# A change to a kernel

A Trainium2 kernel in raw Bass. Each change is traced through the code before it is run; then its result is given, and at the end why.

## The inputs

The reference program's inputs, by name, type and shape:

~~~text
x: float32 [1250, 1024]
src: int32 [20000]
dst: int32 [20000]
edge_type_8: int32 [20000]
L0_gnn_rms_w: float32 [1024]
L0_gnn_W_down: float32 [1024, 256]
L0_gnn_Wl: float32 [256, 256]
L0_gnn_Wr: float32 [256, 256]
L0_gnn_att: float32 [4, 64]
L0_gnn_W_up: float32 [256, 1024]
L1_gnn_W: float32 [1024, 1024]
L1_gnn_a: float32 [1, 2048]
L2_gnn_weight: float32 [8, 1024, 1024]
L2_gnn_root: float32 [1024, 1024]
L2_gnn_bias: float32 [1024]
L2_gnn_w_gate: float32 [2048, 1024]
L2_gnn_b_gate: float32 [1024]
L3_gnn_W: float32 [1024, 1024]
L3_gnn_b: float32 [1024]
~~~

## The kernel

This version passes the check below. Parts that the changes do not touch are left out, as marked.

~~~python
import concourse.bass as bass
from concourse import mybir
from contextlib import ExitStack
F32 = mybir.dt.float32
F32R = mybir.dt.float32r
F16 = mybir.dt.float16
I32 = mybir.dt.int32
ALU = mybir.AluOpType
ACT = mybir.ActivationFunctionType
AX = mybir.AxisListType
P = 128
N = 1250
D = 1024
E = 20000
NT = -(-N // P)
NP = NT * P
TAIL = N - (NT - 1) * P
KD = D // P
HALF = 512
R = 8
HID, H, DH = 256, 4, 64
HK = HID // P
EP = 125
EC = E // EP
SB = 32
NS = NP // SB
CA = EC + NT
# ... lines 28 to 38 left out
QT = 4
QE = QT * P
# ... lines 41 to 43 left out
REC = 3
XB = 4
LN_EPS = 1e-5
class Phase(ExitStack):
    def __init__(self, nc):
        super().__init__()
        self.nc, self.sems = nc, []
        self.callback(self.clear)
    def sem(self, name):
        self.sems.append(self.nc.alloc_semaphore(name))
        return self.sems[-1]
    def clear(self):
        self.nc.clear_and_free_semaphores(self.sems)
        self.nc.all_engine_barrier()
class Count:
    def __init__(self, sem):
        self.sem, self.n = sem, 0
    def up(self, instruction, by=1):
        instruction.then_inc(self.sem, by)
# ... lines 63 to 77 stand in the diff
        self.lo_ready = sem("lo_ready")
        self.used = sem("used")
        self.h_read = sem("h_read")
    def turn(self, pe, ident, b):
        pe.wait_ge(self.h_ready, b + 1)
        for half in range(2):
            if b >= self.deep:
                pe.wait_ge(self.lo_ready, 2 * (b - self.deep) + half + 1)
            for k in range(4):
                last = self.nc.tensor.transpose(self.ps[2 * (b % self.deep) + half][:, k * P:(k + 1) * P],
                                                self.h[:, b % 2, (4 * half + k) * P:(4 * half + k + 1) * P], ident)
            last.then_inc(self.turned, 1)
    def part_hi(self, act, b):
        for half in range(2):
            act.wait_ge(self.turned, 2 * b + half + 1)
            if b >= 2 and half == 0:
                act.wait_ge(self.used, b - 1)
            self.nc.scalar.activation(self.hi[:, b % 2, 4 * half:4 * half + 4, :].rearrange("p k n -> p (k n)"),
                                      self.ps[2 * (b % self.deep) + half][:, :], ACT.Copy).then_inc(self.hi_ready, 1)
    def part_lo(self, dve, b):
        for half in range(2):
            dve.wait_ge(self.hi_ready, 2 * b + half + 1)
            self.nc.vector.tensor_tensor(self.lo[:, b % 2, 4 * half:4 * half + 4, :].rearrange("p k n -> p (k n)"),
                                         self.ps[2 * (b % self.deep) + half][:, :],
                                         self.hi[:, b % 2, 4 * half:4 * half + 4, :].rearrange("p k n -> p (k n)").bitcast(F32),
                                         ALU.subtract).then_inc(self.lo_ready, 1)
    def product(self, pe, b, w_hi, w_lo, banks, width=D, w_ready=None, between=None):
# ... lines 105 to 117 left out
        last.then_inc(self.used, 1)
        return last
class Norm:
    def __init__(self, nc, sb):
        self.nc = nc
        self.parts, self.mv = sb("parts", [P, NT, 2, 6]), sb("mv", [P, NT, 2])
        self.var, self.std = sb("var", [P, NT]), sb("std", [P, NT])
        self.rstd, self.shift = sb("rstd", [P, NT]), sb("shift", [P, NT])
    def begin(self, ctx, tag):
        self.s_var, self.s_std = ctx.sem(tag + "_var"), ctx.sem(tag + "_std")
        self.s_rstd, self.s_ready = ctx.sem(tag + "_rstd"), ctx.sem(tag + "_norm_ready")
    def tile(self, X, b, link):
        self.nc.vector.bn_stats(self.parts[:, b, 0, :], X[:, b, 0:HALF])
        link(self.nc.vector.bn_stats(self.parts[:, b, 1, :], X[:, b, HALF:D]))
        link(self.nc.vector.bn_aggr(self.mv[:, b, :], self.parts[:, b, :, :].rearrange("p a c -> p (a c)")))
    def vector(self, dve):
        self.nc.vector.tensor_scalar_add(self.var[:, :], self.mv[:, :, 1], LN_EPS).then_inc(self.s_var, 1)
        dve.wait_ge(self.s_std, 1)
        self.nc.vector.reciprocal(self.rstd[:, :], self.std[:, :]).then_inc(self.s_rstd, 1)
# ... lines 137 to 142 stand in the diff
        act.wait_ge(self.s_ready, 1)
def act_h(nc, act, ln, X, s, b):
    if b >= 2:
        act.wait_ge(ln.turned, 2 * (b - 2) + 2)
# ... lines 147 to 157 stand in the diff
        self.hi_out = sem("hi_out")
        self.lo_out = sem("lo_out")
    def load(self, sp, ks=range(KD)):
        for k in ks:
            if k >= self.slots:
                sp.wait_ge(self.lo_out, k - self.slots + 1)
            sp.dma_start(self.stage[:, k % self.slots, :], self.dram[k * P:(k + 1) * P, :]).then_inc(self.loaded[k % self.slots], 16)
    def part_hi(self, act, k):
        act.wait_ge(self.loaded[k % self.slots], 16 * (k // self.slots + 1))
        self.nc.scalar.activation(self.hi[:, k, :], self.stage[:, k % self.slots, :], ACT.Copy).then_inc(self.hi_out, 1)
    def part_lo(self, dve, k):
        dve.wait_ge(self.hi_out, k + 1)
        self.nc.vector.tensor_tensor(self.lo[:, k, :], self.stage[:, k % self.slots, :], self.hi[:, k, :].bitcast(F32),
                                     ALU.subtract).then_inc(self.lo_out, 1)
def row_broadcast(dram_row, width):
    return dram_row.rearrange("(a n) -> a n", a=1).to_broadcast([P, width])
def nodes_phase(nc, a, t, cst, X, ps, keep, st):
    with Phase(nc) as ctx:
        def sb(name, shape, dt=F32):
            return ctx.enter_context(nc.sbuf_tensor("e_" + name, shape, dt))
        def sem(name):
            return ctx.sem("e_" + name)
        ident, tri, along16 = cst["ident"], cst["tri"], cst["along16"]
        ln = LayerNormRelu(ctx, nc, "n0", ps, deep=1)
# ... lines 182 to 204 left out
        base16, first = sb("base16", [P, NS], F16), sb("first", [P, 1])
# ... lines 206 to 210 left out
        RING = 6
# ... lines 212 to 222 left out
        s_x = [sem(f"x_in{i}") for i in range(NT)]
        s_w, s_edges, s_rms = sem("w_in"), sem("edges_in"), sem("rms_in")
# ... lines 225 to 231 left out
        s_chain = sem("v_chain")
# ... lines 233 to 242 left out
        WB = 4
        def puts_by(b, step):
            return 4 * b + step + 1
        block = ctx.enter_context(nc.Block())
        @block.sync
        def _(sp):
# ... lines 249 to 251 left out
            for b in range(NT):
                rows = P if b < NT - 1 else TAIL
# ... lines 254 to 267 left out
        def _(pool):
# ... lines 269 to 276 left out
            for g, cs in enumerate(GROUPS):
                n, r, cut = len(cs), g % RING, slice(cs[0], cs[-1] + 1)
# ... lines 279 to 325 left out
        def _(dve):
            chain = Count(s_chain)
            def link(ins):
                chain.up(ins)
                dve.wait_ge(s_chain, chain.n)
# ... lines 331 to 361 left out
                nc.vector.tensor_scalar(keep["last"][:, :], ps[1][:, 65:65 + NS], -1.0, None, ALU.add)
# ... lines 363 to 370 left out
            def rank(g):
                n = (min(3 * g + 3, NS) - 3 * g) * CA
                dve.wait_ge(s_where, g + 1)
                ins = nc.vector.tensor_tensor((acc if g == 0 else prod)[:, 0:n], ps[2 + g % WB][:, 0:n],
# ... lines 375 to 433 left out
            def put(g):
                cs, r = GROUPS[g], g % RING
                n, cut = len(cs), slice(cs[0], cs[-1] + 1)
# ... lines 437 to 460 left out
            for b in range(NT):
                dve.wait_ge(s_x[b], 16)
                st.tile(X, b, link)
# ... lines 464 to 619 left out
def softmax_phase(nc, a, t, cst, ps, keep):
    with Phase(nc) as ctx:
        def sb(name, shape, dt=F32):
            return ctx.enter_context(nc.sbuf_tensor("m_" + name, shape, dt))
        def sem(name):
            return ctx.sem("m_" + name)
        ident, ident16 = cst["ident"], cst["ident16"]
        lsrc, bqs, rst, oh, att, hist = (keep[n] for n in ("lsrc", "bqs", "rst", "oh", "att", "hist"))
        mask = sb("mask", [P, LS, SB], BF16)
        NG, NX, NO, EARLY = 8, 4, 4, 16
# ... lines 630 to 633 left out
        raw, lg, spread = sb("raw", [P, 4 * H]), sb("lg", [P, 4 * H]), sb("spread", [P, 2, 4, H, SB])
        run, top = sb("run", [P, 1 + LS]), sb("top", [P, 4])
# ... lines 636 to 639 left out
        s_rep, s_oht, s_z, s_min = sem("one_hots_turned"), sem("one_hots_out"), sem("targets_spread"), sem("least_taken")
        s_lg, s_v, s_run, s_exp = sem("logits_spread"), sem("logits_turned"), sem("running_max"), sem("exp_done")
        s_pt, s_pto, s_e, s_eo = sem("p_turned"), sem("p_out"), sem("sums_done"), sem("sums_out")
        s_d, s_f, s_scan = sem("rescale_logs"), sem("rescales"), sem("joined")
        s_chain = sem("v_chain")
        rep, zb, vb, pb, eb = ps[0], (ps[1], ps[2]), (ps[3], ps[4]), ps[5], (ps[6], ps[7])
        block = ctx.enter_context(nc.Block())
# ... lines 647 to 702 left out
            def link(ins):
                chain.up(ins)
                dve.wait_ge(s_chain, chain.n)
# ... lines 706 to 800 left out
def up_phase(nc, a, t, cst, X, ps, keep, st):
    with Phase(nc) as ctx:
        def sb(name, shape, dt=F32):
            return ctx.enter_context(nc.sbuf_tensor("u_" + name, shape, dt))
        def sem(name):
            return ctx.sem("u_" + name)
        ident, along16 = cst["ident"], cst["along16"]
        lsrc, bqs, dls, last, hist = keep["lsrc"], keep["bqs"], keep["dls"], keep["last"], keep["hist"]
        NR = 3
# ... lines 810 to 819 left out
        s_w, s_whi, s_wlo, s_tab, s_tab_g = sem("wu_in"), sem("wu_hi_out"), sem("wu_lo_out"), sem("tab_in"), sem("tab_in_g")
        s_norm, s_aT, s_hi, s_lo, s_up, s_xadd = sem("agg_normed"), sem("agg_turned"), sem("agg_hi"), sem("agg_lo"), sem("up_done"), sem("x_added")
        s_one, s_cmm, s_cout = sem("one_hots"), sem("counted"), sem("counts_copied")
        s_out = [sem(f"pairs_out{r}") for r in range(NR)]
        s_chain, s_iota = sem("v_chain"), sem("iota")
        block = ctx.enter_context(nc.Block())
# ... lines 826 to 842 left out
        def _(pool):
            nc.gpsimd.iota(row_i[:, :], pattern=[[1, 1]], base=0, channel_multiplier=1).then_inc(s_iota, 1)
            for s in range(MINE, NS):
                n = nc.gpsimd.value_load(last[0:1, s:s + 1], min_val=0, max_val=LS - 1)
                pool.dma_start(tab[:, s, :], hist[:, bass.ds(n, 1), :].rearrange("p n d -> p (n d)")).then_inc(s_tab_g, 16)
# ... lines 848 to 869 left out
            def link(ins):
                chain.up(ins)
                dve.wait_ge(s_chain, chain.n)
# ... lines 873 to 957 left out
def product_phase(nc, a, t, cst, X, ps, st, tag, weight, finish, keep, new_norm=True):
    with Phase(nc) as ctx:
        ln = LayerNormRelu(ctx, nc, tag, ps, deep=1)
# ... lines 961 to 966 left out
        CHUNKS, HN, WIDE = P // 2, LS // 2, 2 * CW
        CUTS = [(0, CW), (CW, CW)]
        GROUPS = [(c, j) for c in range(CHUNKS) for j in range(len(CUTS))]
        c_in = ctx.enter_context(nc.sbuf_tensor(tag + "_c_in", [P, 3, 2, WIDE], F16))
# ... lines 971 to 973 left out
        block = ctx.enter_context(nc.Block())
# ... lines 975 to 995 left out
        def _(pool):
            f.gpsimd(pool)
# ... lines 998 to 1063 left out
    def __init__(self, nc, ctx, ln, done, ps, X):
        self.nc, self.ln, self.done, self.ps, self.X = nc, ln, done, ps, X
        self.make(ctx)
# ... lines 1067 to 1076 left out
    def scalar(self, act, b):
        pass
    def vector(self, dve, b):
        pass
    def vector_end(self, dve):
        pass
def attention_phase(nc, a, t, cst, X, ps, st, h1, al, ar, keep):
    a_row = a["L1_gnn_a"].rearrange("a n -> (a n)")
    class F(Finish):
        def make(self, ctx):
            def sem(name):
                return ctx.sem("a_" + name)
            self.vec = ctx.enter_context(nc.sbuf_tensor("a_vec", [P, 2 * D], F32))
            self.prod = ctx.enter_context(nc.sbuf_tensor("a_prod", [P, D], F32))
# ... lines 1091 to 1095 left out
        def scalar(self, act, b):
            act.wait_ge(self.ln.used, b + 1)
            for n in range(2):
                last = nc.scalar.activation(h1[:, b, n * HALF:(n + 1) * HALF], self.bank(b, n)[:, :], ACT.Copy)
            last.then_inc(self.done, 1)
# ... lines 1101 to 1117 left out
def neighbour_phase(nc, a, t, cst, X, ps, st, h1, al, ar, dinv, keep):
    with Phase(nc) as ctx:
        def sb(name, shape, dt=F32):
            return ctx.enter_context(nc.sbuf_tensor("q_" + name, shape, dt))
        def sem(name):
            return ctx.sem("q_" + name)
        ident, ones = cst["ident"], cst["ones"]
# ... lines 1125 to 1141 left out
        s_chain, s_u, s_ex, s_pr = sem("v_chain"), sem("u_ready"), sem("ex_ready"), sem("p_ready")
        s_phi, s_plo, s_hhi, s_hlo = sem("p_hi_out"), sem("p_lo_out"), sem("h1_hi_out"), sem("h1_lo_out")
        s_agg, s_neg, s_en, s_x, s_out = sem("agg_done"), sem("neg_ready"), sem("exp_ready"), sem("x_ready"), sem("x_out")
        s_bank, s_listed = sem("banks_read"), sem("listed")
        block = ctx.enter_context(nc.Block())
# ... lines 1147 to 1165 left out
        def _(pool):
            list_puts(nc, pool, t, keep, s_listed, range(PUTS_A1, EC))
# ... lines 1168 to 1209 left out
            def link(ins):
                chain.up(ins)
                dve.wait_ge(s_chain, chain.n)
# ... lines 1213 to 1275 left out
        def _(pe):
# ... lines 1277 to 1286 left out
            for b in range(NT):
# ... lines 1288 to 1292 left out
                for k in range(NT):
# ... lines 1294 to 1298 left out
                    hi, lo = p_hi[:, b % 2, k, :], p_lo[:, b % 2, k, :]
# ... lines 1300 to 1306 left out
def relations_phase(nc, a, t, cst, X, ps, st, keep):
    with Phase(nc) as ctx:
        def sb(name, shape, dt=F32):
            return ctx.enter_context(nc.sbuf_tensor("r_" + name, shape, dt))
        def sem(name):
            return ctx.sem("r_" + name)
        ident, along, bq = cst["ident"], cst["along"], keep["bq"]
# ... lines 1314 to 1317 left out
        WS, YB, GB, CB, HB = 4, 3, 2 * QT, 2, 6
# ... lines 1319 to 1329 left out
        stage = sb("stage", [P, WS, HALF])
        w_hi, w_lo = sb("w_hi", [P, KD, HALF], F32R), sb("w_lo", [P, KD, HALF], F32R)
# ... lines 1332 to 1336 left out
        oh, bias = early[:, :].rearrange("p (u e) -> p u e", e=QE), early[:, :].bitcast(F32)
# ... lines 1338 to 1342 left out
        s_h, s_turned, s_hi, s_lo, s_h2out = sem("h_ready"), sem("h_turned"), sem("hT_hi"), sem("hT_lo"), sem("h2_out")
        s_w, s_whi, s_wlo, s_wfree = [sem(f"w_in{i}") for i in range(WS)], sem("w_hi_out"), sem("w_lo_out"), sem("w_used")
        s_prod, s_yev, s_dev, s_yout = sem("products"), sem("y_copied"), sem("u_or_z_read"), [sem(f"y_out{i}") for i in range(YB)]
        s_meta, s_split, s_bias, s_u0 = sem("list_in"), sem("list_split"), sem("gate_bias_in"), sem("bias_in")
        s_chain = sem("v_chain")
# ... lines 1348 to 1350 left out
        block = ctx.enter_context(nc.Block())
# ... lines 1352 to 1417 left out
        def _(act):
# ... lines 1419 to 1425 left out
            def w_part(n):
                act.wait_ge(s_w[n % WS], 16 * (n // WS + 1))
                if n >= KD:
                    act.wait_ge(s_wfree, n - KD + 1)
                nc.scalar.activation(w_hi[:, n % KD, :], stage[:, n % WS, :], ACT.Copy).then_inc(s_whi, 1)
# ... lines 1431 to 1470 left out
        def _(dve):
            chain = Count(s_chain)
            def link(ins):
                chain.up(ins)
                dve.wait_ge(s_chain, chain.n)
# ... lines 1476 to 1484 left out
            def w_part(n):
                dve.wait_ge(s_whi, n + 1)
                nc.vector.tensor_tensor(w_lo[:, n % KD, :], stage[:, n % WS, :], w_hi[:, n % KD, :].bitcast(F32), ALU.subtract).then_inc(s_wlo, 1)
            def one_hots(i, u):
                cols = slice(i * QT, (i + 1) * QT)
# ... lines 1490 to 1533 left out
            def read(s):
                w, b = divmod(s, NT)
                cut = slice((w % 2) * HALF, (w % 2 + 1) * HALF)
# ... lines 1537 to 1589 left out
        def _(pe):
            def turn(b):
# ... lines 1592 to 1628 left out
            for s in range(SLOTS):
# ... lines 1630 to 1636 left out
                for k in range(KD):
                    if b == 0:
                        pe.wait_ge(s_wlo, w * KD + k + 1)
                    if w == 0 and k % 4 == 0:
                        pe.wait_ge(s_lo, 2 * b + k // 4 + 1)
                    rows = slice(b * P, (b + 1) * P)
                    nc.tensor.matmul(ps[s % 4][:, :], hT_hi[:, k, rows], w_hi[:, k, :], start=(k == 0), stop=False)
                    nc.tensor.matmul(ps[s % 4][:, :], hT_hi[:, k, rows], w_lo[:, k, :], start=False, stop=False)
                    last = nc.tensor.matmul(ps[s % 4][:, :], hT_lo[:, k, rows], w_hi[:, k, :], start=False, stop=(k == KD - 1))
# ... lines 1646 to 1651 left out
                        count(3 * (s - C0) + k // 4)
                if b == NT - 1:
                    pe.wait_ge(s_wfree, (w + 1) * KD)
                    nc.tensor.sem_inc(s_prod, 1)
                else:
                    last.then_inc(s_prod, 1)
                if 0 <= 3 * (s - C0) + 2 < NQ:
# ... lines 1659 to 1693 stand in the diff
                        w.part_hi(act, k)
                for n in range(2):
                    if b == 0:
                        w.part_hi(act, n)
# ... lines 1698 to 1707 stand in the diff
            def link(ins_):
                chain.up(ins_)
                dve.wait_ge(s_chain, chain.n)
# ... lines 1711 to 1755 stand in the diff
                    turn(b + 1)
                if b >= 2:
                    pe.wait_ge(s_z, b - 1)
                for k in range(KD):
                    if b == 0:
# ... lines 1761 to 1912 stand in the diff
        pads, along_i = ctx.enter_context(nc.sbuf_tensor("cst_pads", [P, LT, REC], I32)), ctx.enter_context(nc.sbuf_tensor("cst_along", [P, P], I32))
        block = ctx.enter_context(nc.Block())
        @block.sync
        def _(sp):
            sp.wait_ge(s_pads, 3)
            sp.dma_start(t["list"].rearrange("(p t) w -> p (t w)", p=P), pads[:, :, :].rearrange("p t w -> p (t w)")).then_inc(s_filled, 16)
            sp.wait_ge(s_filled, 16)
        @block.gpsimd
        def _(pool):
            nc.gpsimd.iota(pads[:, :, :], pattern=[[0, LT], [0, REC]], base=0, channel_multiplier=R).then_inc(s_pads, 1)
            nc.gpsimd.memset(cst["ident"][:, :], 0.0).then_inc(s_set, 1)
# ... lines 1924 to 1935 left out
        def _(dve):
            nc.vector.memset(cst["ones"][:, :], 1.0)
            nc.vector.memset(cst["ones16"][:, :], 1.0)
            dve.wait_ge(s_sel, 2)
            nc.vector.tensor_copy(cst["ident16"][:, :], cst["ident"][:, :])
            nc.vector.tensor_copy(cst["along"][:, :], along_i[:, :])
def gnn_kernel(nc, a, out, stop=None):
    t = {"xl": nc.dram_tensor("t_xl", [NP, XL], F32, kind="Internal").ap(),
         "xr": nc.dram_tensor("t_xr", [NP, 2 * HID], F32, kind="Internal").ap(),
         "list": nc.dram_tensor("t_list", [LT * P, REC], I32, kind="Internal").ap(),
         "inv": nc.dram_tensor("t_inv", [NP * R, 1], F32, kind="Internal").ap(),
         "y0": nc.dram_tensor("t_y0", [NP * R, HALF], F32, kind="Internal").ap(),
         "y1": nc.dram_tensor("t_y1", [NP * R, HALF], F32, kind="Internal").ap(),
         "counts": nc.dram_tensor("t_counts", [NP, NP], F32, kind="Internal").ap(),
         "tiles": nc.dram_tensor("t_tiles", [LS, P * CW], F16, kind="Internal").ap()}
    for n in ("x2", "x3", "h2", "zx"):
        t[n] = nc.dram_tensor("t_" + n, [NP, D], F32, kind="Internal").ap()
    with Phase(nc) as ctx:
        def sb(name, shape, dt=F32):
            return ctx.enter_context(nc.sbuf_tensor(name, shape, dt))
# ... lines 1956 to 1961 stand in the diff
        st = Norm(nc, sb)
        keep = {"bq": sb("bq", [P, NQ], I32), "sel": sb("sel", [P, 2, NS], F16)}
        with nc.sbuf_tensor("rec", [P, EC, REC], I32) as rec, nc.sbuf_tensor("cell", [P, EC], I32) as cell:
            keep["rec"], keep["cell"] = rec, cell
            with ExitStack() as lists:
                def listed(name, shape, dt=F32):
                    return lists.enter_context(nc.sbuf_tensor(name, shape, dt))
# ... lines 1969 to 1971 left out
                keep["dls16"] = listed("dls16", [P, LS], F16)
                keep["oh"], keep["last"] = listed("oh", [P, LS, SB], F16), listed("last", [P, NS], I32)
                nodes_phase(nc, a, t, cst, X, ps, keep, st)
                keep["hist"] = listed("hist", [P, LS, HD])
                softmax_phase(nc, a, t, cst, ps, keep)
                up_phase(nc, a, t, cst, X, ps, keep, st)
            with nc.sbuf_tensor("h1", [P, NT, D], F32) as h1:
# ... lines 1979 to 1987 stand in the diff
    import numpy as _np
    import concourse.bacc as _bacc
    from concourse import mybir as _mybir
    from concourse.bass_utils import run_bass_kernel_spmd as _run
    nc = _bacc.Bacc("TRN2", target_bir_lowering=False, num_devices=1)
    arrays, args = {}, {}
    for name in _INS:
        x = _np.ascontiguousarray(inputs[name])
        arrays[f"in_{name}_dram"] = x
        args[name] = nc.dram_tensor(f"in_{name}_dram", x.shape, _mybir.dt.from_np(x.dtype), kind="ExternalInput").ap()
    out = nc.dram_tensor("out_0_dram", (N, D), _mybir.dt.float32, kind="ExternalOutput").ap()
# ... lines 1999 to 2001 left out
~~~

## The check

Each version is built for the chip and then run in the instruction-level simulator with its race detector on. The run must end, and the outputs must be finite and agree with the reference within bounds. A version can fail by a data race, a semaphore race, a deadlock, NaN or inf, wrong values, a read of memory that it has not written, or a refusal by the build. The simulator fills memory that was never written with NaN and refuses most reads of bytes that still belong to an earlier tile. The race detector takes semaphore waits and drains, with what follows from them, as order. Queue order serves between TensorE's matmuls and transposes, except in the row-tile case below; on another engine it does not order a compute instruction's write after an earlier compute instruction's read, whatever the distance. It also counts as data races, when nothing orders them, two engines on one PSUM bank and 32-partition quadrant, reads included; two matmuls from different row tiles of one tiling mode into one bank and quadrant; and two Pool instructions in which different Q7 cores both read or both write the same 16 partitions, the cores being counted from each operand's start partition. A wait on an engine's compute instruction covers its earlier compute instructions. Most reads of SBUF or PSUM bytes last written under another tensor's name are refused, padding included.

## Change 1, to the kernel above

~~~diff
--- before.py
+++ after.py
@@ -63,15 +63,14 @@
         self.n += by
         return self.n
 class LayerNormRelu:
-    def __init__(self, ctx, nc, tag, ps, deep=2):
+    def __init__(self, ctx, nc, tag, ps, deep=2, bufs=None):
         def sem(name):
             return ctx.sem(f"{tag}_{name}")
         def sb(name, shape, dt):
             return ctx.enter_context(nc.sbuf_tensor(f"{tag}_{name}", shape, dt))
         self.nc, self.ps, self.deep = nc, ps, deep
-        self.h = sb("h", [P, 2, D], F32)
-        self.hi = sb("hi", [P, 2, KD, P], F32R)
-        self.lo = sb("lo", [P, 2, KD, P], F32R)
+        self.h, self.hi, self.lo = bufs if bufs is not None else (
+            sb("h", [P, 2, D], F32), sb("hi", [P, 2, KD, P], F32R), sb("lo", [P, 2, KD, P], F32R))
         self.h_ready = sem("h_ready")
         self.turned = sem("turned")
         self.hi_ready = sem("hi_ready")
@@ -137,6 +136,17 @@
         dve.wait_ge(self.s_rstd, 1)
         self.nc.vector.scalar_tensor_tensor(out=self.shift[:, :], in0=self.mv[:, :, 0], scalar=-1.0, in1=self.rstd[:, :],
                                             op0=ALU.mult, op1=ALU.mult).then_inc(self.s_ready, 1)
+    def part_var(self, cols):
+        self.nc.vector.tensor_scalar_add(self.var[:, cols], self.mv[:, cols, 1], LN_EPS).then_inc(self.s_var, 1)
+    def part_vector(self, dve, cols, i):
+        dve.wait_ge(self.s_std, i + 1)
+        self.nc.vector.reciprocal(self.rstd[:, cols], self.std[:, cols]).then_inc(self.s_rstd, 1)
+        dve.wait_ge(self.s_rstd, i + 1)
+        self.nc.vector.scalar_tensor_tensor(out=self.shift[:, cols], in0=self.mv[:, cols, 0], scalar=-1.0, in1=self.rstd[:, cols],
+                                            op0=ALU.mult, op1=ALU.mult).then_inc(self.s_ready, 1)
+    def part_scalar(self, act, cols, i):
+        act.wait_ge(self.s_var, i + 1)
+        self.nc.scalar.activation(self.std[:, cols], self.var[:, cols], ACT.Sqrt).then_inc(self.s_std, 1)
     def scalar(self, act):
         act.wait_ge(self.s_var, 1)
         self.nc.scalar.activation(self.std[:, :], self.var[:, :], ACT.Sqrt).then_inc(self.s_std, 1)
@@ -147,11 +157,11 @@
     nc.scalar.activation(ln.h[:, b % 2, :], X[:, b, :], ACT.Relu, bias=s.shift[:, b:b + 1],
                          scale=s.rstd[:, b:b + 1]).then_inc(ln.h_ready, 1)
 class Weights:
-    def __init__(self, ctx, nc, tag, dram, width=D, slots=4):
+    def __init__(self, ctx, nc, tag, dram, width=D, slots=4, stage=None):
         def sem(name):
             return ctx.sem(f"{tag}_{name}")
         self.nc, self.dram, self.slots = nc, dram, slots
-        self.stage = ctx.enter_context(nc.sbuf_tensor(f"{tag}_stage", [P, slots, width], F32))
+        self.stage = ctx.enter_context(nc.sbuf_tensor(f"{tag}_stage", [P, slots, width], F32)) if stage is None else stage
         self.hi = ctx.enter_context(nc.sbuf_tensor(f"{tag}_hi", [P, KD, width], F32R))
         self.lo = ctx.enter_context(nc.sbuf_tensor(f"{tag}_lo", [P, KD, width], F32R))
         self.loaded = [sem(f"loaded{i}") for i in range(slots)]
@@ -1659,35 +1669,113 @@
                     count(3 * (s - C0) + 2)
                 for n in quads_at(2 * s + 1):
                     sums(n)
-def gate_phase(nc, a, t, cst, X, ps, st):
+def tail_phase(nc, a, t, cst, X, x_at, ps, st, dinv, out):
     with Phase(nc) as ctx:
         def sb(name, shape, dt=F32):
             return ctx.enter_context(nc.sbuf_tensor("z_" + name, shape, dt))
+        def at_next():
+            return -(-nc.sbuf_base // 32) * 32
+        def placed(name, shape, dt, offset):
+            return nc.alloc_sbuf_tensor_at("z_" + name, shape, dt, offset=offset)
         def sem(name):
             return ctx.sem("z_" + name)
-        w = Weights(ctx, nc, "zw", a["L2_gnn_w_gate"][0:D, :])
+        ident = cst["ident"]
+        st.begin(ctx, "l3s")
+        stage = sb("stage", [P, 4, D])
+        wa_hi, wa_lo = sb("wa_hi", [P, KD, HALF], F32R), sb("wa_lo", [P, KD, HALF], F32R)
+        h = sb("h", [P, 2, D])
         hi, lo = sb("hi", [P, 2, KD, P], F32R), sb("lo", [P, 2, KD, P], F32R)
-        th = sb("th", [P, 2, D])
+        w_at = at_next()
+        w = Weights(ctx, nc, "zw", a["L2_gnn_w_gate"][0:D, :], stage=stage)
+        more_at = at_next()
+        sb("more", [P, 2, D])
+        in_at = at_next()
         ins = {n: sb(n, [P, 2, D]) for n in ("zx", "h2", "x2")}
+        ROW = 4 * D
+        wb_hi, wb_lo = placed("wb_hi", [P, KD, HALF], F32R, w_at), placed("wb_lo", [P, KD, HALF], F32R, w_at + 4 * ROW)
+        y_lo, y_hi = placed("y_lo", [P, NT, D], F32R, more_at - 8 * ROW), placed("y_hi", [P, NT, D], F32R, x_at)
+        v, bias = placed("v", [P, 2, D], F32, in_at), placed("bias", [P, D], F32, in_at + 2 * ROW)
+        c_first = placed("c", [P, 2, NP], F32R, in_at + 3 * ROW)
+        ln = LayerNormRelu(ctx, nc, "l3", ps, bufs=(h, hi, lo))
         arrived = [sem("in0"), sem("in1")]
         s_turn, s_hi, s_lo, s_mm, s_th, s_z, s_x, s_out = (sem(n) for n in (
-            "turned", "hi_out", "lo_out", "product_done", "tanh_ready", "z_ready", "x_ready", "x_out"))
+            "turned", "hi_out", "lo_out", "product_done", "tanh_ready", "z_ready", "x_ready", "x3_out"))
+        s_in, s_wturn, s_whi, s_wlo, s_bias = [sem(f"w_in{o}") for o in range(KD)], sem("w_turned"), sem("w_hi_out"), sem("w_lo_out"), sem("bias_in")
+        s_done, s_v, s_yhi, s_ylo = sem("l_read"), sem("v_ready"), sem("y_hi_out"), sem("y_lo_out")
+        s_c, s_x3 = [sem(f"c_in{k}") for k in range(NT)], [sem("x3_in0"), sem("x3_in1")]
+        s_sums, s_add, s_final = sem("sums_done"), sem("x_added"), sem("out")
         s_chain = sem("v_chain")
+        EARLY, LATE = slice(0, 8), slice(8, NT)
+        def counts(k):
+            if k < 2:
+                return c_first[:, k, :]
+            room = (wa_hi, wa_lo, wb_hi)[(k - 2) // 3]
+            return room[:, :, :].rearrange("p k n -> p (k n)")[:, (k - 2) % 3 * NP:((k - 2) % 3 + 1) * NP]
+        def group(g):
+            if g < KD:
+                o, n, whi, wlo = g // 2, g % 2, wa_hi, wa_lo
+            else:
+                o, n, whi, wlo = 4 + g % 4, (g - KD) // 4, wb_hi, wb_lo
+            where = (slice(None), slice(4 * n, 4 * n + 4), slice(o % 4 * P, (o % 4 + 1) * P))
+            return o, n, whi[where], wlo[where]
+        def w_bank(g):
+            return ps[2 + g % 2] if g < KD else ps[5 + g % 2]
         block = ctx.enter_context(nc.Block())
         @block.sync
         def _(sp):
+            def l_row(o):
+                if o < 4:
+                    sp.wait_ge(w.lo_out, 4 + o + 1)
+                else:
+                    sp.wait_ge(s_wturn, 2 * (o - 4) + 2)
+                sp.dma_start(stage[:, o % 4, :], a["L3_gnn_W"][o * P:(o + 1) * P, :]).then_inc(s_in[o], 16)
             w.load(sp)
             for b in range(NT):
+                if b == 2:
+                    for o in range(4):
+                        l_row(o)
                 if b >= 2:
                     sp.wait_ge(s_x, b - 1)
                 for n in ins:
                     sp.dma_start(ins[n][:, b % 2, :], t[n][b * P:(b + 1) * P, :]).then_inc(arrived[b % 2], 16)
+                if b in (5, 7, 9):
+                    l_row((b + 3) // 2)
+            l_row(7)
             for b in range(NT):
                 sp.wait_ge(s_x, b + 1)
                 sp.dma_start(t["x3"][b * P:(b + 1) * P, :], X[:, b, :]).then_inc(s_out, 16)
+            sp.dma_start(bias[:, :], row_broadcast(a["L3_gnn_b"], D)).then_inc(s_bias, 16)
             sp.wait_ge(s_out, 16 * NT)
+            sp.wait_ge(ln.turned, 2 * NT)
+            for b in range(NT + 1):
+                if b < NT:
+                    if b >= 2:
+                        sp.wait_ge(s_final, 16 * (b - 1))
+                    sp.dma_start(h[:, b % 2, :], t["x3"][b * P:(b + 1) * P, :]).then_inc(s_x3[b % 2], 16)
+                if b >= 1:
+                    q = b - 1
+                    rows = P if q < NT - 1 else TAIL
+                    sp.wait_ge(s_add, q + 1)
+                    sp.dma_start(out[q * P:q * P + rows, :], h[0:rows, q % 2, :]).then_inc(s_final, 16)
+            sp.wait_ge(s_final, 16 * NT)
+        @block.gpsimd
+        def _(pool):
+            for k in range(NT):
+                if k == 0:
+                    pool.wait_ge(s_x, NT)
+                if k == 2:
+                    pool.wait_ge(ln.used, NT)
+                pool.dma_start(counts(k), t["counts"][k * P:(k + 1) * P, :]).then_inc(s_c[k], 16)
         @block.scalar
         def _(act):
+            def w_part(g):
+                act.wait_ge(s_wturn, g + 1)
+                nc.scalar.activation(group(g)[2], w_bank(g)[:, :].rearrange("p (k n) -> p k n", n=P), ACT.Copy).then_inc(s_whi, 1)
+            def y_part(c):
+                act.wait_ge(s_v, c + 1)
+                if c == 0:
+                    act.wait_ge(s_out, 16 * NT)
+                nc.scalar.activation(y_hi[:, c, :], v[:, c % 2, :], ACT.Copy).then_inc(s_yhi, 1)
             for b in range(NT):
                 if b == 1:
                     for k in range(2, KD):
@@ -1698,10 +1786,29 @@
                     act.wait_ge(s_turn, 2 * b + n + 1)
                     if b >= 2 and n == 0:
                         act.wait_ge(s_mm, b - 1)
-                    nc.scalar.activation(hi[:, b % 2, 4 * n:4 * n + 4, :].rearrange("p k n -> p (k n)"), ps[2 * (b % 2) + n][:, :], ACT.Copy).then_inc(s_hi, 1)
+                    nc.scalar.activation(hi[:, b % 2, 4 * n:4 * n + 4, :].rearrange("p k n -> p (k n)"), ps[n][:, :], ACT.Copy).then_inc(s_hi, 1)
+                nc.scalar.activation(X[:, b, :], X[:, b, :], ACT.Tanh).then_inc(s_th, 1)
                 if b >= 2:
-                    act.wait_ge(s_x, b - 1)
-                nc.scalar.activation(th[:, b % 2, :], X[:, b, :], ACT.Tanh).then_inc(s_th, 1)
+                    w_part(b - 2)
+            st.part_scalar(act, EARLY, 0)
+            act_h(nc, act, ln, X, st, 0)
+            act_h(nc, act, ln, X, st, 1)
+            act.wait_ge(s_mm, NT - 1)
+            ln.part_hi(act, 0)
+            for g in range(KD, 2 * KD):
+                w_part(g)
+            for b in range(1, NT):
+                if b == 3:
+                    st.part_scalar(act, LATE, 1)
+                if b + 1 < NT:
+                    act_h(nc, act, ln, X, st, b + 1)
+                if b == 1:
+                    act.wait_ge(s_mm, NT)
+                ln.part_hi(act, b)
+                if b >= 2:
+                    y_part(b - 2)
+            y_part(NT - 2)
+            y_part(NT - 1)
         @block.vector
         def _(dve):
             chain = Count(s_chain)
@@ -1711,45 +1818,122 @@
             def lows(b):
                 for n in range(2):
                     dve.wait_ge(s_hi, 2 * b + n + 1)
-                    nc.vector.tensor_tensor(lo[:, b % 2, 4 * n:4 * n + 4, :].rearrange("p k n -> p (k n)"), ps[2 * (b % 2) + n][:, :],
+                    nc.vector.tensor_tensor(lo[:, b % 2, 4 * n:4 * n + 4, :].rearrange("p k n -> p (k n)"), ps[n][:, :],
                                             hi[:, b % 2, 4 * n:4 * n + 4, :].rearrange("p k n -> p (k n)").bitcast(F32), ALU.subtract).then_inc(s_lo, 1)
-            for b in range(NT + 1):
+            def w_part(g):
+                dve.wait_ge(s_whi, g + 1)
+                nc.vector.tensor_tensor(group(g)[3], w_bank(g)[:, :].rearrange("p (k n) -> p k n", n=P), group(g)[2].bitcast(F32), ALU.subtract).then_inc(s_wlo, 1)
+            def z(c):
+                u = c % 2
+                dve.wait_ge(arrived[u], 48 * (c // 2 + 1))
+                dve.wait_ge(s_mm, c + 1)
+                for n in range(2):
+                    cut = slice(n * HALF, (n + 1) * HALF)
+                    last = nc.vector.tensor_tensor(ins["zx"][:, u, cut], ps[4 + 2 * u + n][:, :], ins["zx"][:, u, cut], ALU.add)
+                last.then_inc(s_z, 1)
+            def mix(c, step):
+                zx, h2, x2 = (ins[n][:, c % 2, :] for n in ("zx", "h2", "x2"))
+                if step == 0:
+                    dve.wait_ge(s_th, c + 1)
+                    nc.vector.tensor_tensor(X[:, c, :], X[:, c, :], h2, ALU.subtract).then_inc(s_chain, 1)
+                if step == 1:
+                    dve.wait_ge(s_z, c + 1)
+                    dve.wait_ge(s_chain, chain.n)
+                    nc.vector.tensor_tensor(X[:, c, :], X[:, c, :], zx, ALU.mult).then_inc(s_chain, 1)
+                if step == 2:
+                    nc.vector.tensor_tensor(x2, x2, h2, ALU.add).then_inc(s_chain, 1)
+                if step < 3:
+                    chain.n += 1
+                else:
+                    dve.wait_ge(s_chain, chain.n)
+                    nc.vector.tensor_tensor(X[:, c, :], x2, X[:, c, :], ALU.add).then_inc(s_x, 1)
+            def stats(c):
+                dve.wait_ge(s_x, c + 1)
+                st.tile(X, c, link)
+            def finish(c):
+                dve.wait_ge(ln.used, c + 1)
+                for n in range(2):
+                    cut = slice(n * HALF, (n + 1) * HALF)
+                    last = nc.vector.tensor_tensor(v[:, c % 2, cut], ps[4 + 2 * (c % 2) + n][:, :], bias[:, cut], ALU.add)
+                last.then_inc(s_done, 1)
+                dve.wait_ge(s_done, c + 1)
+                nc.vector.tensor_scalar(v[:, c % 2, :], v[:, c % 2, :], dinv[:, c:c + 1], None, ALU.mult).then_inc(s_v, 1)
+            def y_part(c):
+                dve.wait_ge(s_yhi, c + 1)
+                nc.vector.tensor_tensor(y_lo[:, c, :], v[:, c % 2, :], y_hi[:, c, :].bitcast(F32), ALU.subtract).then_inc(s_ylo, 1)
+            for b in range(NT):
                 if b == 0:
                     w.part_lo(dve, 0)
                     w.part_lo(dve, 1)
-                if b < NT:
-                    lows(b)
+                lows(b)
                 if b == 0:
                     for k in range(2, KD):
                         w.part_lo(dve, k)
+                if b >= 2:
+                    w_part(b - 2)
                 if b >= 1:
-                    c = b - 1
-                    u = c % 2
-                    zx, h2, x2 = (ins[n][:, u, :] for n in ("zx", "h2", "x2"))
-                    dve.wait_ge(arrived[u], 48 * (c // 2 + 1))
-                    dve.wait_ge(s_mm, c + 1)
-                    for n in range(2):
-                        cut = slice(n * HALF, (n + 1) * HALF)
-                        last = nc.vector.tensor_tensor(zx[:, cut], ps[4 + 2 * u + n][:, :], zx[:, cut], ALU.add)
-                    chain.up(last)
-                    dve.wait_ge(s_chain, chain.n)
-                    nc.vector.sem_inc(s_z, 1)
-                    dve.wait_ge(s_th, c + 1)
-                    link(nc.vector.tensor_tensor(th[:, u, :], th[:, u, :], h2, ALU.subtract))
-                    link(nc.vector.tensor_tensor(th[:, u, :], th[:, u, :], zx, ALU.mult))
-                    link(nc.vector.tensor_tensor(x2, x2, h2, ALU.add))
-                    nc.vector.tensor_tensor(X[:, c, :], x2, th[:, u, :], ALU.add).then_inc(s_x, 1)
-                    dve.wait_ge(s_x, b)
-                    st.tile(X, c, link)
+                    z(b - 1)
+                    for step in range(4):
+                        mix(b - 1, step)
+                    stats(b - 1)
+                if b == EARLY.stop:
+                    st.part_var(EARLY)
+                    st.part_vector(dve, EARLY, 0)
+            ln.part_lo(dve, 0)
+            z(NT - 1)
+            for g in range(KD, 2 * KD):
+                w_part(g)
+                if (g - KD) % 2 == 0:
+                    mix(NT - 1, (g - KD) // 2)
+            ln.part_lo(dve, 1)
+            stats(NT - 1)
+            st.part_var(LATE)
+            dve.wait_ge(s_bias, 16)
+            for b in range(2, NT + 2):
+                if b == 4:
+                    st.part_vector(dve, LATE, 1)
+                if b < NT:
+                    ln.part_lo(dve, b)
+                finish(b - 2)
+                if b >= 3:
+                    y_part(b - 3)
+            y_part(NT - 1)
+            for b in range(NT):
+                dve.wait_ge(s_x3[b % 2], 16 * (b // 2 + 1))
+                dve.wait_ge(s_sums, b + 1)
+                for n in range(2):
+                    cut = slice(n * HALF, (n + 1) * HALF)
+                    last = nc.vector.scalar_tensor_tensor(out=h[:, b % 2, cut], in0=ps[2 * (b % 4) + n][:, :], scalar=dinv[:, b:b + 1],
+                                                          in1=h[:, b % 2, cut], op0=ALU.mult, op1=ALU.add)
+                last.then_inc(s_add, 1)
         @block.tensor
         def _(pe):
             def turn(b):
                 for n in range(2):
-                    if b >= 2:
-                        pe.wait_ge(s_lo, 2 * (b - 2) + n + 1)
+                    if b >= 1:
+                        pe.wait_ge(s_lo, 2 * (b - 1) + n + 1)
                     for k in range(4):
-                        last = nc.tensor.transpose(ps[2 * (b % 2) + n][:, k * P:(k + 1) * P], X[:, b, (4 * n + k) * P:(4 * n + k + 1) * P], cst["ident"][:, :])
+                        last = nc.tensor.transpose(ps[n][:, k * P:(k + 1) * P], X[:, b, (4 * n + k) * P:(4 * n + k + 1) * P], ident[:, :])
                     last.then_inc(s_turn, 1)
+            def w_turn(g):
+                o, n = group(g)[0:2]
+                pe.wait_ge(s_in[o], 16)
+                if g >= 2:
+                    pe.wait_ge(s_wlo, g - 1)
+                for k in range(4):
+                    last = nc.tensor.transpose(w_bank(g)[:, k * P:(k + 1) * P], stage[:, o % 4, (4 * n + k) * P:(4 * n + k + 1) * P], ident[:, :])
+                last.then_inc(s_wturn, 1)
+            def half_step(b, k, n):
+                whi, wlo = ((wa_hi, wa_lo), (wb_hi, wb_lo))[n]
+                for x_, w_, first, end in ((hi, whi, k == 0, False), (hi, wlo, False, False), (lo, whi, False, k == KD - 1)):
+                    last = nc.tensor.matmul(ps[4 + 2 * (b % 2) + n][:, :], x_[:, b % 2, k, :], w_[:, k, :], start=first, stop=end)
+                return last
+            def spread(b, k):
+                for y, first, end in ((y_hi, k == 0, False), (y_lo, False, k == NT - 1)):
+                    for n in range(2):
+                        last = nc.tensor.matmul(ps[2 * (b % 4) + n][:, :], counts(k)[:, b * P:(b + 1) * P], y[:, k, n * HALF:(n + 1) * HALF], start=first, stop=end)
+                if k == NT - 1:
+                    last.then_inc(s_sums, 1)
             turn(0)
             for b in range(NT):
                 if b + 1 < NT:
@@ -1761,152 +1945,51 @@
                         pe.wait_ge(w.lo_out, k + 1)
                     if k % 4 == 0:
                         pe.wait_ge(s_lo, 2 * b + k // 4 + 1)
-                    for x_, w_, f, e in ((hi, w.hi, k == 0, False), (hi, w.lo, False, False), (lo, w.hi, False, k == KD - 1)):
+                    for x_, w_, first, end in ((hi, w.hi, k == 0, False), (hi, w.lo, False, False), (lo, w.hi, False, k == KD - 1)):
                         for n in range(2):
-                            last = nc.tensor.matmul(ps[4 + 2 * (b % 2) + n][:, :], x_[:, b % 2, k, :], w_[:, k, n * HALF:(n + 1) * HALF], start=f, stop=e)
+                            last = nc.tensor.matmul(ps[4 + 2 * (b % 2) + n][:, :], x_[:, b % 2, k, :], w_[:, k, n * HALF:(n + 1) * HALF], start=first, stop=end)
+                    if k == 3 and 1 <= b <= KD:
+                        w_turn(b - 1)
+                    if b == NT - 1 and k in (5, 6):
+                        pe.wait_ge(s_wlo, KD)
+                        ln.turn(pe, ident[:, :], k - 5)
                 last.then_inc(s_mm, 1)
-def linear_phase(nc, a, t, cst, X, ps, st, dinv):
-    with Phase(nc) as ctx:
-        def sb(name, shape, dt=F32):
-            return ctx.enter_context(nc.sbuf_tensor("l_" + name, shape, dt))
-        def sem(name):
-            return ctx.sem("l_" + name)
-        ln = LayerNormRelu(ctx, nc, "l3", ps)
-        st.begin(ctx, "l3s")
-        stage = sb("stage", [P, KD, D])
-        w_hi, w_lo = sb("w_hi", [P, KD, D], F32R), sb("w_lo", [P, KD, D], F32R)
-        bias = sb("bias", [P, D])
-        s_in, s_bias = [sem(f"w_in{o}") for o in range(KD)], sem("bias_in")
-        s_turn, s_hi, s_lo, s_done, s_chain = sem("w_turned"), sem("w_hi_out"), sem("w_lo_out"), sem("read"), sem("v_chain")
-        block = ctx.enter_context(nc.Block())
-        @block.sync
-        def _(sp):
-            for o in range(KD):
-                sp.dma_start(stage[:, o, :], a["L3_gnn_W"][o * P:(o + 1) * P, :]).then_inc(s_in[o], 16)
-            sp.dma_start(bias[:, :], row_broadcast(a["L3_gnn_b"], D)).then_inc(s_bias, 16)
-        @block.scalar
-        def _(act):
-            st.scalar(act)
-            act_h(nc, act, ln, X, st, 0)
-            act_h(nc, act, ln, X, st, 1)
-            for g in range(2 * KD):
-                o, n = g // 2, g % 2
-                if g == 2:
-                    ln.part_hi(act, 0)
-                act.wait_ge(s_turn, g + 1)
-                nc.scalar.activation(w_hi[:, 4 * n:4 * n + 4, o * P:(o + 1) * P], ps[4 + g % 4][:, :].rearrange("p (k n) -> p k n", n=P), ACT.Copy).then_inc(s_hi, 1)
-            for b in range(NT):
-                if b >= 1:
-                    if b + 1 < NT:
-                        act_h(nc, act, ln, X, st, b + 1)
-                    ln.part_hi(act, b)
-        @block.vector
-        def _(dve):
-            st.vector(dve)
-            for g in range(2 * KD):
-                o, n = g // 2, g % 2
-                if g == 2:
-                    ln.part_lo(dve, 0)
-                dve.wait_ge(s_hi, g + 1)
-                nc.vector.tensor_tensor(w_lo[:, 4 * n:4 * n + 4, o * P:(o + 1) * P], ps[4 + g % 4][:, :].rearrange("p (k n) -> p k n", n=P),
-                                        w_hi[:, 4 * n:4 * n + 4, o * P:(o + 1) * P].bitcast(F32), ALU.subtract).then_inc(s_lo, 1)
-            dve.wait_ge(s_bias, 16)
-            for b in range(NT + 1):
-                if 1 <= b < NT:
-                    ln.part_lo(dve, b)
-                if b >= 1:
-                    c = b - 1
-                    dve.wait_ge(ln.used, c + 1)
-                    for n in range(2):
-                        cut = slice(n * HALF, (n + 1) * HALF)
-                        last = nc.vector.tensor_tensor(X[:, c, cut], ps[4 + 2 * (c % 2) + n][:, :], bias[:, cut], ALU.add)
-                    last.then_inc(s_done, 1)
-                    dve.wait_ge(s_done, c + 1)
-                    nc.vector.tensor_scalar(X[:, c, :], X[:, c, :], dinv[:, c:c + 1], None, ALU.mult).then_inc(s_chain, 1)
-            dve.wait_ge(s_chain, NT)
-        @block.tensor
-        def _(pe):
-            ln.turn(pe, cst["ident"][:, :], 0)
-            ln.turn(pe, cst["ident"][:, :], 1)
-            for g in range(2 * KD):
-                o, n = g // 2, g % 2
-                pe.wait_ge(s_in[o], 16)
-                if g >= 4:
-                    pe.wait_ge(s_lo, g - 3)
-                for k in range(4):
-                    last = nc.tensor.transpose(ps[4 + g % 4][:, k * P:(k + 1) * P], stage[:, o, (4 * n + k) * P:(4 * n + k + 1) * P], cst["ident"][:, :])
-                last.then_inc(s_turn, 1)
-            pe.wait_ge(s_lo, 2 * KD)
-            for b in range(NT):
-                if 1 <= b and b + 1 < NT:
-                    ln.turn(pe, cst["ident"][:, :], b + 1)
+            pe.wait_ge(s_z, NT - 1)
+            for k in range(KD):
+                if k % 4 == 0:
+                    pe.wait_ge(ln.lo_ready, k // 4 + 1)
+                half_step(0, k, 0)
+                if k == 1:
+                    pe.wait_ge(s_z, NT)
+                w_turn(KD + k)
+            for k in range(KD):
+                if k % 4 == 0:
+                    pe.wait_ge(s_wlo, KD + k + 4)
+                last = half_step(0, k, 1)
+            last.then_inc(ln.used, 1)
+            for b in range(1, NT):
+                if b + 1 < NT:
+                    ln.turn(pe, ident[:, :], b + 1)
                 if b >= 2:
                     pe.wait_ge(s_done, b - 1)
-                ln.product(pe, b, w_hi, w_lo, [ps[4 + 2 * (b % 2)], ps[5 + 2 * (b % 2)]])
-def spread_phase(nc, a, t, cst, X, ps, dinv, out):
-    with Phase(nc) as ctx:
-        def sb(name, shape, dt=F32):
-            return ctx.enter_context(nc.sbuf_tensor("f_" + name, shape, dt))
-        def sem(name):
-            return ctx.sem("f_" + name)
-        c = sb("c", [P, NT, NP], F32R)
-        y_hi, y_lo = sb("y_hi", [P, NT, D], F32R), sb("y_lo", [P, NT, D], F32R)
-        x3 = sb("x3", [P, 2, D])
-        s_c = [sem(f"c_in{k}") for k in range(NT)]
-        s_hi, s_lo = sem("y_hi_out"), sem("y_lo_out")
-        s_x, s_mm, s_add, s_out = [sem("x_in0"), sem("x_in1")], sem("sums_done"), sem("x_added"), sem("out")
-        block = ctx.enter_context(nc.Block())
-        @block.gpsimd
-        def _(pool):
-            for k in range(NT):
-                pool.dma_start(c[:, k, :], t["counts"][k * P:(k + 1) * P, :]).then_inc(s_c[k], 16)
-        @block.scalar
-        def _(act):
-            for k in range(NT):
-                nc.scalar.activation(y_hi[:, k, :], X[:, k, :], ACT.Copy).then_inc(s_hi, 1)
-        @block.sync
-        def _(sp):
-            for b in range(NT + 1):
-                if b < NT:
-                    if b >= 2:
-                        sp.wait_ge(s_out, 16 * (b - 1))
-                    sp.dma_start(x3[:, b % 2, :], t["x3"][b * P:(b + 1) * P, :]).then_inc(s_x[b % 2], 16)
-                if b >= 1:
-                    q = b - 1
-                    rows = P if q < NT - 1 else TAIL
-                    sp.wait_ge(s_add, q + 1)
-                    sp.dma_start(out[q * P:q * P + rows, :], x3[0:rows, q % 2, :]).then_inc(s_out, 16)
-            sp.wait_ge(s_out, 16 * NT)
-        @block.vector
-        def _(dve):
-            for k in range(NT):
-                dve.wait_ge(s_hi, k + 1)
-                nc.vector.tensor_tensor(y_lo[:, k, :], X[:, k, :], y_hi[:, k, :].bitcast(F32), ALU.subtract).then_inc(s_lo, 1)
-            for b in range(NT):
-                dve.wait_ge(s_x[b % 2], 16 * (b // 2 + 1))
-                dve.wait_ge(s_mm, b + 1)
-                for n in range(2):
-                    cut = slice(n * HALF, (n + 1) * HALF)
-                    last = nc.vector.scalar_tensor_tensor(out=x3[:, b % 2, cut], in0=ps[2 * (b % 4) + n][:, :], scalar=dinv[:, b:b + 1],
-                                                          in1=x3[:, b % 2, cut], op0=ALU.mult, op1=ALU.add)
-                last.then_inc(s_add, 1)
-        @block.tensor
-        def _(pe):
-            def step(b, k):
-                for y, f, e in ((y_hi, k == 0, False), (y_lo, False, k == NT - 1)):
-                    for n in range(2):
-                        last = nc.tensor.matmul(ps[2 * (b % 4) + n][:, :], c[:, k, b * P:(b + 1) * P], y[:, k, n * HALF:(n + 1) * HALF], start=f, stop=e)
-                if k == NT - 1:
-                    last.then_inc(s_mm, 1)
-            for k in range(NT):
-                pe.wait_ge(s_c[k], 16)
-                pe.wait_ge(s_lo, k + 1)
-                for b in range(4):
-                    step(b, k)
+                for k in range(KD):
+                    if k % 4 == 0:
+                        pe.wait_ge(ln.lo_ready, 2 * b + k // 4 + 1)
+                    half_step(b, k, 0)
+                    last = half_step(b, k, 1)
+                last.then_inc(ln.used, 1)
+            for first, ks in ((0, range(2)), (2, range(2)), (0, range(2, NT))):
+                for k in ks:
+                    pe.wait_ge(s_c[k], 16)
+                    pe.wait_ge(s_ylo, k + 1)
+                    for b in range(first, 4 if k >= 2 else first + 2):
+                        if b >= 2 and k == 0:
+                            pe.wait_ge(s_done, NT - 3 + b)
+                        spread(b, k)
             for b in range(4, NT):
                 pe.wait_ge(s_add, b - 3)
                 for k in range(NT):
-                    step(b, k)
+                    spread(b, k)
 def constants(nc, cst, t):
     with Phase(nc) as ctx:
         s_set, s_sel, s_pads, s_filled = (ctx.sem(n) for n in ("cst_set", "cst_selected", "pads_ready", "list_filled"))
@@ -1956,6 +2039,7 @@
         ps = [ctx.enter_context(nc.psum_tensor(f"bank{i}", [P, HALF], F32)) for i in range(8)]
         cst = {"ident": sb("ident", [P, P]), "tri": sb("tri", [P, CA], F16), "ident16": sb("ident16", [P, P], F16), "along": sb("along", [P, P]),
                "ones": sb("ones", [P, 2]), "ones16": sb("ones16", [P, 2], F16)}
+        x_at = -(-nc.sbuf_base // 32) * 32
         X = sb("x", [P, NT, D])
         al, ar, dinv = sb("al", [P, NT]), sb("ar", [P, NT]), sb("dinv", [P, NT])
         constants(nc, cst, t)
@@ -1979,9 +2063,7 @@
                 attention_phase(nc, a, t, cst, X, ps, st, h1, al, ar, keep)
             neighbour_phase(nc, a, t, cst, X, ps, st, h1, al, ar, dinv, keep)
         relations_phase(nc, a, t, cst, X, ps, st, keep)
-        gate_phase(nc, a, t, cst, X, ps, st)
-        linear_phase(nc, a, t, cst, X, ps, st, dinv)
-        spread_phase(nc, a, t, cst, X, ps, dinv, out)
+        tail_phase(nc, a, t, cst, X, x_at, ps, st, dinv, out)
 _INS = ["x", "src", "dst", "edge_type_8", "L0_gnn_rms_w", "L0_gnn_W_down", "L0_gnn_Wl", "L0_gnn_Wr", "L0_gnn_att", "L0_gnn_W_up",
         "L1_gnn_W", "L1_gnn_a", "L2_gnn_weight", "L2_gnn_root", "L2_gnn_bias", "L2_gnn_w_gate", "L2_gnn_b_gate", "L3_gnn_W", "L3_gnn_b"]
 def kernel(**inputs):
~~~

### Trace

**Step 1. The diff in order.**
- `LayerNormRelu` takes `bufs`; h, hi and lo may come from outside.
- `Norm` gains `part_var`, `part_vector` and `part_scalar` over column slices, using s_var, s_std, s_rstd and s_ready.
- `Weights` takes an outside `stage`.
- `tail_phase` replaces three phases. New SBUF: stage, wa_hi, wa_lo, h, hi, lo, more, ins. Overlays: wb_hi, wb_lo, y_lo, y_hi, v, bias, c_first.
- Sync: W rows interleaved, the x3 round trip, the output. Pool: counts into c_first, wa_hi, wa_lo and wb_hi.
- ACT: tanh in place in X, gate transposes on banks 0 and 1, W groups, norm parts, y_hi.
- DVE: `z`, `mix`, `stats`, `finish`, `y_part`, the norm parts.
- PE: `w_turn`, `half_step`, `spread`, with `ln.turn` inside gate tile 9.
- `gnn_kernel`: `x_at`, and the new call.

**Step 2. Overlay addresses.** ROW is 4096 bytes. w.hi takes w_at+0..8 ROW and w.lo takes 8..16, so more_at is w_at+16. wb_hi and wb_lo take 0..4 and 4..8, all inside w.hi. y_lo (10 ROW) starts at more_at-8 and covers w.lo and `more` exactly. v covers zx, bias covers h2 slot 0, and c_first (2.5 ROW) runs from 3 to 5.5, inside ins. The shapes fit.

**Step 3. When is w.hi free for wb_hi?** ACT `w_part(8)` waits `s_wturn` 9. `w_turn(8)` follows all products of gate tile 9 on PE, and a wait on it covers them. DVE's wb_lo write waits s_whi 9, which follows the same chain. Ordered.

**Step 4. hi and lo shared by gate and layer 3.** `ln.part_hi(act, 0)` writes slot 0, last read by gate tile 8. `act.wait_ge(s_mm, NT - 1)` is 9 increments, covering tiles 0..8. Slot 1 is held for tile 9 and freed by `act.wait_ge(s_mm, NT)` at b = 1. DVE's lo writes follow hi_ready and inherit both.

**Step 5. PSUM banks.** Gate turns use banks 0 and 1; turn(b) waits s_lo 2(b-1)+n+1, so turn(1) half 0 waits 1 and turn(9) waits 17 and 18. W groups 0..7 use banks 2 and 3, with s_wlo g-1 before reuse. `ln.turn(0)` at k = 5 of tile 9 needs banks 0 and 1: s_lo 20 was waited at k = 4. `ln.turn(1)` needs banks 2 and 3: s_wlo 8 was waited. Groups 8..15 use banks 5 and 6. Bank 5 held tile 8, whose z(8) is covered by s_z 9. Group 9 uses bank 6, which held tile 9; s_z 10 is waited at k = 1 before `w_turn(9)`. `half_step(0, k, 1)` uses bank 5 only after s_wlo 12, 16; group 14, the last on bank 5, is number 15. At k = 0 the wait is KD+0+4 = 12, so is bank 5 still being read for groups 12 and 14?

**Step 6. Bank 5 closer.** All eight `w_turn` calls precede the second k loop. At k = 0, s_wlo 12 says groups 0..11 are finished. `group(g)` gives index (g-8)//4, so groups 8..11 supply k rows 0..3. But `w_bank(12)` and `w_bank(14)` are bank 5, because 5+g%2 is 5 for even g. Before `w_turn(14)` PE waits s_wlo 13, covering group 12, and before `w_turn(15)` it waits 14. Group 14 can still be read by ACT or DVE while `half_step(0, 0, 1)` writes: its output bank is 4+2·0+1 = 5. With `start=first` it overwrites group 14's transpose. The program's own waits reach only 14 by then, and the group is the fifteenth. Nothing orders PE's k = 0..3 matmuls into bank 5 with ACT's and DVE's reads of group 14. This is a PSUM conflict, and the Trainium skill's PSUM page says colliding accesses to one bank and quadrant are an error.

**Step 7. The norm hand-over.** The old `scalar` ends with `act.wait_ge(self.s_ready, 1)`. `part_scalar` waits s_var, issues Sqrt with an s_std increment, and stops. The tail then runs:
`st.part_scalar(act, EARLY, 0)`
`act_h(nc, act, ln, X, st, 0)`
`act_h` for b = 0 has no wait, since `if b >= 2` guards its only one. It reads `s.shift[:, 0:1]` and `s.rstd[:, 0:1]`. Those are written by DVE in `part_vector(dve, EARLY, 0)`, which starts only after s_std 1, the increment of that same Sqrt. No ACT wait lies between the Sqrt and the activation. So the DVE reciprocal and shift writes are unordered with ACT's reads for tile 0, and equally for tile 1.

**Step 8. Might another wait cover it?** ACT's last waits are s_turn 20, s_wturn 8 and s_var 1, all reached without s_ready. DVE's `part_vector` can only follow the Sqrt, so no earlier ACT wait can cover it. The race exists on every schedule, and ACT would tend to use the earlier layer's scale. For LATE, `act_h(8)` at b = 7 waits turned 14; turn(6) needs lo_ready from `part_lo(4)`, which DVE issues after `part_vector(dve, LATE, 1)`. That half is ordered.

**Step 9. Deadlock around the early norm.** DVE at b = 8 holds at s_std 1, which ACT reaches after its b = 9 trip. That trip needs turn(9), which needs lows(8), issued earlier in DVE's b = 8 trip. Its w_part(7) needs `w_turn(7)`, which needs s_wlo 6, already 7. No cycle.

**Step 10. v reuse.** `finish(c)` writes v[c%2], last read by DVE's `y_part(c-2)`, issued after `finish(c-1)`. Its s_ylo increment is not waited on by DVE, and the wait on `ln.used` does not depend on it. For c = 2, `y_part(0)` and the write in `finish(2)` have only queue order. This looks like a second write-after-read race.

**Step 11. Space.** Tail tensors are 4+8+2+4+16+2+6 = 42 ROW = 172032 bytes, and X is 40960: 212992, exactly 208 KiB. Constants and norm tensors add a few KiB. The SBUF page of the Trainium skill puts usable space at about 208 KiB after descriptor scratch. The sizes behind bq and the builder's exact reserve are not shown, so a refusal stays possible but unproved.

**Step 12. Weighing.** Certain on every schedule is step 7, the early scale and shift read without s_ready. The bank 5 overlap and the v reuse are further unordered pairs of the same class. A space refusal would come first if the reserve is strict. Wrong values would follow only if the detector stayed silent. The forecast is a data race.

Verdict before the run: it fails with a data race (chance of passing: 4 in 100).

### Result

The version was refused by the build.

~~~text
AssertionError: ran out of SBUF while allocating tensor z_x2 (dt.float32[128, 2, 1024]); need 8192B, have 4928B (base=224416, top=229344)
  line 2081, in kernel: gnn_kernel(nc, args, out)
  line 2066, in gnn_kernel: tail_phase(nc, a, t, cst, X, x_at, ps, st, dinv, out)
  line 1693, in tail_phase: ins = {n: sb(n, [P, 2, D]) for n in ("zx", "h2", "x2")}
  line 1675, in sb: return ctx.enter_context(nc.sbuf_tensor("z_" + name, shape, dt))
~~~

## Trying a fix

The message puts z_x2's need at 8192 bytes with 4928 left: top 229344 minus base 224416. Everything before it fitted; the shortage is 3264. The change's `sb("more", [P, 2, D])` reserves 8192 bytes that stay idle through the gate, serving only `y_lo[:, 8:10]`. A repair must free 3264 bytes without overlapping live data. Dropping `more` lets y_lo's tail take zx, dead after the last `mix`; v then moves to stage, which `ln.used` 1 proves free, since every `w_turn` precedes it. bias and c keep their places. Three ordering faults behind the refusal are mended too: step 7's missing s_ready wait, step 6's group 14 on bank 5, and step 10's reuse of v, which `part_vector` covers at c = 2 but nothing covers from c = 3.

~~~diff
--- before.py
+++ after.py
@@ -1682,4 +1682,5 @@
         ident = cst["ident"]
         st.begin(ctx, "l3s")
+        stage_at = at_next()
         stage = sb("stage", [P, 4, D])
         wa_hi, wa_lo = sb("wa_hi", [P, KD, HALF], F32R), sb("wa_lo", [P, KD, HALF], F32R)
@@ -1688,12 +1689,10 @@
         w_at = at_next()
         w = Weights(ctx, nc, "zw", a["L2_gnn_w_gate"][0:D, :], stage=stage)
-        more_at = at_next()
-        sb("more", [P, 2, D])
         in_at = at_next()
         ins = {n: sb(n, [P, 2, D]) for n in ("zx", "h2", "x2")}
         ROW = 4 * D
         wb_hi, wb_lo = placed("wb_hi", [P, KD, HALF], F32R, w_at), placed("wb_lo", [P, KD, HALF], F32R, w_at + 4 * ROW)
-        y_lo, y_hi = placed("y_lo", [P, NT, D], F32R, more_at - 8 * ROW), placed("y_hi", [P, NT, D], F32R, x_at)
-        v, bias = placed("v", [P, 2, D], F32, in_at), placed("bias", [P, D], F32, in_at + 2 * ROW)
+        y_lo, y_hi = placed("y_lo", [P, NT, D], F32R, in_at - 8 * ROW), placed("y_hi", [P, NT, D], F32R, x_at)
+        v, bias = placed("v", [P, 2, D], F32, stage_at), placed("bias", [P, D], F32, in_at + 2 * ROW)
         c_first = placed("c", [P, 2, NP], F32R, in_at + 3 * ROW)
         ln = LayerNormRelu(ctx, nc, "l3", ps, bufs=(h, hi, lo))
@@ -1792,4 +1791,5 @@
                     w_part(b - 2)
             st.part_scalar(act, EARLY, 0)
+            act.wait_ge(st.s_ready, 1)
             act_h(nc, act, ln, X, st, 0)
             act_h(nc, act, ln, X, st, 1)
@@ -1853,4 +1853,6 @@
             def finish(c):
                 dve.wait_ge(ln.used, c + 1)
+                if c >= 2:
+                    dve.wait_ge(s_ylo, c - 1)
                 for n in range(2):
                     cut = slice(n * HALF, (n + 1) * HALF)
@@ -1965,5 +1967,5 @@
             for k in range(KD):
                 if k % 4 == 0:
-                    pe.wait_ge(s_wlo, KD + k + 4)
+                    pe.wait_ge(s_wlo, 2 * KD)
                 last = half_step(0, k, 1)
             last.then_inc(ln.used, 1)
~~~

Without `more`, z_x2 ends at the message's base, 224416, leaving 4928 bytes. The overlay of zx by y_lo follows the chain wait in `mix`, and v follows all stage reads. The added waits name increments already issued or reachable: s_ready 1 comes from DVE after the Sqrt, s_wlo 16 from the last `w_part`, s_ylo from an earlier `y_part`. No cycle appears. The remaining risk is the never-built `alloc_sbuf_tensor_at` overlays and an unseen race in this long phase. Chance of passing: 77 in 100.

The patched version passed the check.

The patch cures the refusal: the patched version builds and passes the check, though it was not run on a chip. The two added waits and the raised count were not tested alone, so the run proves none of them necessary. `pe.wait_ge(s_wlo, 2 * KD)` orders slightly more than bank 5 needs: at k = 0, count 15 covers group 14, and 16 also holds the matmuls for group 15 on bank 6.

## Why change 1 failed

The deciding rule is the allocator's, as the message states it: each tensor must fit between base and top. Here every `placed` overlay lies over tensors that must themselves fit. Before the change, gate, linear and spread were three phases, each with its own `Phase` context that released its buffers on exit. The merged phase holds its buffers together, so every reservation counts at once.

On a chip. The build refuses this version, so no program exists and nothing reaches a chip.

The trace in hindsight. Step 11 went wrong. It added the tail and X to 212992 bytes, "exactly 208 KiB", took about 208 KiB as usable from the SBUF page, added "a few KiB", and still called a refusal "possible but unproved". Those figures already exceed the limit, since the constants and norm tensors are not zero. The message fits: the tail's 163840 bytes before `z_x2` put its start at 60576, and less X's 40960 that leaves 19616, likely 16384 of scratch and 3232 of small tensors, the constants and norm tensors among them. Step 12 then ranked a race first, although a build refusal precedes any run.

Step 10 picked a wrong trip. For c = 2, `part_vector(dve, LATE, 1)` waits for a reciprocal issued after `y_part(0)`, which orders the pair. From c = 3 nothing printed does; the patched version adds `dve.wait_ge(s_ylo, c - 1)`.

The faults of steps 6 and 7 are sound by the code, but no run showed them. The patched version has neither: it waits with `pe.wait_ge(s_wlo, 2 * KD)` and `act.wait_ge(st.s_ready, 1)`.

To carry over. When phases are merged and their buffers overlaid, add the new tensors in bytes to everything still alive and to the reserved scratch. A sum that reaches the limit before the small tensors are counted is a refusal, and it comes ahead of any race.
